# A change to a kernel

A Trainium2 kernel in Tile. Each change is traced through the code before it is run; then its result is given, and at the end why.

## The inputs

From the reference program:

~~~python
kernel_name = 'mk_hybrid_d2_jaxref_r8_1fa5bc'
~~~

The reference program's inputs, by name, type and shape:

~~~text
L0_attn_a_x: float32 [32, 256, 128]
L0_attn_a_ln_gamma: float32 [128]
L0_attn_a_ln_beta: float32 [128]
L0_attn_a_in_w_f: float32 [512, 128]
L0_attn_a_conv_w_f: float32 [256, 1, 4]
L0_attn_a_conv_b_f: float32 [256]
L0_attn_a_xp_w_f: float32 [40, 256]
L0_attn_a_dtp_w_f: float32 [256, 8]
L0_attn_a_dtp_b_f: float32 [256]
L0_attn_a_A_log_f: float32 [256, 16]
L0_attn_a_D_f: float32 [256]
L0_attn_a_out_w_f: float32 [128, 256]
L0_attn_a_in_w_b: float32 [512, 128]
L0_attn_a_conv_w_b: float32 [256, 1, 4]
L0_attn_a_conv_b_b: float32 [256]
L0_attn_a_xp_w_b: float32 [40, 256]
L0_attn_a_dtp_w_b: float32 [256, 8]
L0_attn_a_dtp_b_b: float32 [256]
L0_attn_a_A_log_b: float32 [256, 16]
L0_attn_a_D_b: float32 [256]
L0_attn_a_out_w_b: float32 [128, 256]
L0_attn_a_proj_w: float32 [128, 256]
L0_attn_a_proj_b: float32 [128]
L0_attn_b_A: float32 [128, 128]
L0_attn_b_B: float32 [128, 128]
L0_attn_b_C: float32 [128, 128]
L0_attn_b_gamma: float32 [128]
L0_attn_b_beta: float32 [128]
L0_ffn_dw_kernel: float32 [128, 1, 3]
L0_ffn_dw_bias: float32 [128]
L0_ffn_pw_w: float32 [128, 128]
L0_ffn_pw_b: float32 [128]
L0_ffn_router_w: float32 [8, 128]
L0_ffn_router_b: float32 [8]
L0_ffn_expert_w: float32 [8, 128, 128]
L0_ffn_expert_b: float32 [8, 128]
L0_ffn_out_w: float32 [128, 128]
L0_ffn_out_b: float32 [128]
L0_ffn_norm_w: float32 [128]
L0_ffn_ff_down_w: float32 [32, 128]
L0_ffn_ff_down_b: float32 [32]
L0_ffn_ff_up_w: float32 [128, 32]
L0_ffn_ff_up_b: float32 [128]
L1_attn_a_qkv_w: float32 [128, 384]
L1_attn_a_qkv_b: float32 [384]
L1_attn_a_rq_w: float32 [128, 32]
L1_attn_a_rq_b: float32 [32]
L1_attn_a_rkv_w: float32 [128, 64]
L1_attn_a_rkv_b: float32 [64]
L1_attn_a_rout_w: float32 [32, 128]
L1_attn_a_rout_b: float32 [128]
L1_attn_a_out_w: float32 [128, 128]
L1_attn_a_out_b: float32 [128]
L1_attn_a_gl_w: float32 [8, 1]
L1_attn_a_gr_w: float32 [8, 1]
L1_attn_b_Wq: float32 [128, 128]
L1_attn_b_Wk: float32 [128, 128]
L1_attn_b_Wv: float32 [128, 128]
L1_attn_b_Wo: float32 [128, 128]
L1_ffn_ln_gamma: float32 [128]
L1_ffn_ln_beta: float32 [128]
L1_ffn_router_w: float32 [128, 8]
L1_ffn_gate_up_w: float32 [8, 128, 1024]
L1_ffn_down_w: float32 [8, 512, 128]
L1_ffn_shared_gate_up_w: float32 [128, 256]
L1_ffn_shared_down_w: float32 [128, 128]
~~~

## The kernel

This version passes the check below. Parts that the changes do not touch are left out, as marked.

~~~python
from contextlib import ExitStack
import ml_dtypes
import numpy as np
import concourse.bacc as bacc
import concourse.bass as bass
import concourse.tile as tile
from concourse import mybir
from concourse._compat import with_exitstack
from concourse.bass_utils import run_bass_kernel_spmd
F32 = mybir.dt.float32
BF16 = mybir.dt.bfloat16
AF = mybir.ActivationFunctionType
ALU = mybir.AluOpType
AX = mybir.AxisListType
PSUM = bass.MemoryType.PSUM
P = 128
B, L = 32, 256
NT = B * L
CH = 512
NCH = NT // CH
DI, DS, DTR, DCONV = 256, 16, 8, 4
E = 8
H, HD = 16, 8
LH, NLAT = 4, 64
FF = 512
NEG = -1.0e30
SCALE = float(1.0 / np.sqrt(HD))
# ... lines 28 to 49 left out
def spaced(w, x):
    w = np.asarray(w)
    out = np.zeros((w.shape[0], 8, 16), np.float32)
    out[:, :, :HD] = w.reshape(w.shape[0], 2, 8, HD)[:, x]
    return out.reshape(w.shape[0], P)
def pack_inputs(i):
    mam, com, att, row, taps = (Packed() for _ in range(5))
# ... lines 57 to 99 left out
    att.add("wv", i[p + "qkv_w"][:, 2 * P :])
    row.add("bv", i[p + "qkv_b"][2 * P :].reshape(1, -1))
    att.add("rq", i[p + "rq_w"])
# ... lines 103 to 132 left out
def shape_constants():
    c = Packed()
    c.add("ident", np.eye(P, dtype=np.float32))
    c.add("center", np.eye(P, dtype=np.float32) - np.float32(1.0 / P))
    c.add("mean", np.full((P, 1), 1.0 / P, np.float32))
    c.add("mhalf", np.full((P, 4), -0.5, np.float32))
# ... lines 139 to 141 left out
    par = (feat[:, None] // 16) % 2 == np.arange(2)[None]
    c1.add("par", par.astype(np.float32))
    c1.add("ninth", (feat[:, None] % 16 == HD).astype(np.float32))
# ... lines 145 to 151 left out
    c1.add("lheads", (np.arange(32)[:, None] // HD == np.arange(LH)[None]).astype(np.float32))
    rv = np.zeros((P, 2, 32), np.float32)
    for pr in range(2):
        for j in range(2):
            h = 2 * pr + j
            rv[j * NLAT : (j + 1) * NLAT, pr, h * HD : (h + 1) * HD] = 1.0
    c1.add("rvmask", rv)
    half = HD // 2
    inv = np.float32(10000.0) ** (-np.arange(half, dtype=np.float32) * np.float32(2.0) / np.float32(HD))
    ang = (np.arange(L, dtype=np.float32)[:, None] * inv[None]).astype(np.float32)
# ... lines 162 to 165 left out
    c1.add("cosq", cos * SCALE)
    c1.add("sinq", sin * SCALE)
# ... lines 168 to 170 left out
    k = np.arange(L)[None]
    def add_mask(allowed, reps):
        return np.tile(np.where(allowed, 0.0, NEG), (1, reps))
    q1 = q + P
    first = (k < q)[:, :P]
    window = (k < q1) & (k >= q1 - P) & (k >= 1)
    lat = np.arange(NLAT)[None]
    kk, qq = np.arange(P)[:, None], np.arange(L)[None]
    before = np.where(qq < P, kk < qq, (kk >= qq - P) & (kk >= 1))
    masks = np.concatenate(
        [
            np.eye(P),
            add_mask(first, 4),
            add_mask(window, 2),
            add_mask(before, 2),
            add_mask((kk < qq)[:, :P], 4),
            add_mask((k <= q)[:, :P], 4),
            add_mask((kk <= qq)[:, :P], 4),
            add_mask(lat < q // 4, LH),
            add_mask(lat < q1 // 4, LH),
# ... lines 191 to 193 left out
    return c, c1, masks
@with_exitstack
def hybrid_kernel(ctx: ExitStack, tc, x_d, out_d, d, packs):
    nc = tc.nc
    mam, com, att, row, tap, cst, cst1 = (packs[k] for k in ("mam", "com", "att", "row", "tap", "cst", "cst1"))
    keep = ctx.enter_context(tc.tile_pool(name="keep", bufs=1))
    xs = [keep.tile([P, CH], F32, name=f"x{c}") for c in range(NCH)]
# ... lines 201 to 204 left out
    for c in range(NCH):
        nc.sync.dma_start(xs[c], x_d[:, c * CH : (c + 1) * CH])
    nc.scalar.dma_start(row_t, d["row"].partition_broadcast(P))
    late_t = {}
    def K(name):
        return cst.view(cst_t, name) if name in cst.at else cst1.view(late_t["cst1"], name)
    def W(name):
        return com.view(com_t, name) if name in com.at else att.view(late_t["att"], name)
    def R(name):
        s, _, w = row.at[name]
        return row_t[:, s : s + w]
    ident = K("ident")
    def two(ap):
        return ap.rearrange("p (b t) -> p b t", b=2)
    def spread_rstd(pool, ps, sq, eps):
        vps = ps.tile([P, CH], F32, tag="m", name="vps")
        for t in range(4):
            nc.tensor.matmul(vps[:, t : t + 1], sq[:, t * P : (t + 1) * P], K("mean"), start=True, stop=True)
        var = pool.tile([P, 4], F32, tag="ln_var", name="var")
        nc.vector.tensor_scalar_add(var, vps[:, 0:4], eps)
        rstd = pool.tile([P, 4], F32, tag="ln_rstd", name="rstd")
        nc.gpsimd.tensor_tensor(rstd, var, K("mhalf"), ALU.pow)
        rb = ps.tile([P, CH], F32, tag="m", name="rb")
        for t in range(4):
            nc.tensor.matmul(
                rb[:, t * P : (t + 1) * P], rstd[:, t : t + 1].to_broadcast([P, P]), ident, start=True, stop=True
            )
        return rb
    def norm(pool, ps, src):
        cps = ps.tile([P, CH], F32, tag="m", name="cps")
        nc.tensor.matmul(cps, K("center"), src, start=True, stop=True)
        sq = pool.tile([P, CH], F32, tag="ln_sq", name="sq")
        nc.scalar.activation(sq, cps, AF.Square)
# ... lines 238 to 243 stand in the diff
    with ExitStack() as ph:
        wp = ph.enter_context(tc.tile_pool(name="mw", bufs=1))
        p1 = ph.enter_context(tc.tile_pool(name="m1", bufs=1))
        ps = ph.enter_context(tc.tile_pool(name="mps", bufs=2, space=PSUM))
        mam_t = wp.tile([P, mam.n], F32, name="mam_t")
        nc.scalar.dma_start(mam_t, d["mam"])
        tap_t = p1.tile([P, tap.n], F32, name="tap_t")
        nc.scalar.dma_start(tap_t, d["tap"].partition_broadcast(P))
        nc.gpsimd.dma_start(com_t, d["com"])
        def M(name):
            return mam.view(mam_t, name)
        wconv, A = {}, {}
        for s in "fb":
            wconv[s] = wp.tile([P, DCONV, DI], F32, name="wconv" + s)
            at, _, w = tap.at[s]
# ... lines 259 to 262 left out
            nc.scalar.activation(ea.rearrange("p h n -> p (h n)"), M("A_log" + s), AF.Exp)
# ... lines 264 to 266 left out
        xnp = p1.tile([P, B, L + 2 * PAD], F32, name="xnp")
        nc.gpsimd.memset(xnp[:, :, 0:PAD], 0.0)
        nc.gpsimd.memset(xnp[:, :, L + PAD : L + 2 * PAD], 0.0)
        with tc.tile_pool(name="mln", bufs=3) as lp:
            for c in range(NCH):
                xin = lp.tile([P, CH], F32, tag="xin", name="xin")
                layernorm(lp, ps, xs[c], xin)
                nc.gpsimd.tensor_add(xs[c], xs[c], xin)
                xc, rb = norm(lp, ps, xin)
                t = lp.tile([P, CH], F32, tag="ln_t", name="t")
                nc.vector.scalar_tensor_tensor(t, xc, M("g"), rb, ALU.mult, ALU.mult)
                nc.vector.tensor_scalar_add(xnp[:, 2 * c : 2 * c + 2, PAD : PAD + L], two(t), M("b"))
        p2 = ph.enter_context(tc.tile_pool(name="m2", bufs=2))
        p3 = ph.enter_context(tc.tile_pool(name="m3", bufs=3))
        for c in range(NCH):
            bb = slice(2 * c, 2 * c + 2)
            act, gate = {}, {}
            for s in "fb":
                act[s] = p2.tile([P, 2, CH], F32, tag="act" + s, name="act" + s)
                gate[s] = p2.tile([P, 2, CH], F32, tag="gate" + s, name="gate" + s, bufs=1)
                for h in range(2):
                    ips = ps.tile([P, CH], F32, tag="m", name="ips")
                    for j in range(DCONV):
                        at = j if s == "f" else 2 * PAD - j
                        nc.tensor.matmul(
                            ips,
                            wconv[s][:, j, h * P : (h + 1) * P],
                            xnp[:, bb, at : at + L],
# ... lines 295 to 297 left out
                    nc.scalar.activation(act[s][:, h, :], ips, AF.Silu, bias=M("conv_b" + s)[:, h : h + 1])
                    zps = ps.tile([P, CH], F32, tag="m", name="zps")
                    nc.tensor.matmul(
                        zps,
                        M("in_w" + s)[:, DI + h * P : DI + (h + 1) * P],
                        xnp[:, bb, PAD : PAD + L],
# ... lines 304 to 308 left out
            for s in "fb":
# ... lines 310 to 315 left out
                nc.scalar.copy(xdbl, dps[0:NX, :])
                delta = p2.tile([P, 2, CH], F32, tag="delta", name="delta")
                du = p2.tile([P, 2, CH], F32, tag="du", name="du")
                for h in range(2):
                    tps = ps.tile([P, CH], F32, tag="m", name="tps")
                    nc.tensor.matmul(
                        tps, M("dtp" + s)[:, h * P : (h + 1) * P], xdbl[0:DTR, :], start=True, stop=True
                    )
                    bias = M("dtp_b" + s)[:, h : h + 1]
                    pos = p2.tile([P, CH], F32, tag="sp_pos", name="pos", bufs=1)
                    nc.scalar.activation(pos, tps, AF.Relu, bias=bias)
                    u = p2.tile([P, CH], F32, tag="sp_u", name="u", bufs=1)
                    nc.scalar.activation(u, tps, AF.Abs, bias=bias)
                    nc.scalar.activation(u, u, AF.Exp, scale=-1.0)
# ... lines 330 to 339 left out
                for n in range(DS):
                    bps = ps.tile([P, CH], F32, tag="bc", name="bps")
                    nc.tensor.matmul(
                        bps, ident[0:NX, DTR + n : DTR + n + 1].to_broadcast([NX, P]), xdbl, start=True, stop=True
                    )
                    bsb = p3.tile([P, CH], F32, tag="bsb", name="bsb")
                    nc.scalar.copy(bsb, bps)
                    cps = ps.tile([P, CH], F32, tag="cc", name="cps")
                    nc.tensor.matmul(
                        cps,
                        ident[0:NX, DTR + DS + n : DTR + DS + n + 1].to_broadcast([NX, P]),
# ... lines 351 to 354 left out
                    for h in range(2):
                        dA = p3.tile([P, CH], F32, tag="dA", name="dA")
                        nc.scalar.activation(dA, delta[:, h, :], AF.Exp, scale=A[s][:, h, n : n + 1])
                        dBu = p3.tile([P, CH], F32, tag="dBu", name="dBu")
                        nc.gpsimd.tensor_mul(dBu, du[:, h, :], bsb)
                        hs = p3.tile([P, CH], F32, tag="hs", name="hs")
                        for b in range(2):
                            cut = slice(b * L, (b + 1) * L)
                            views = [t[:, cut] if s == "f" else t[:, cut][:, ::-1] for t in (hs, dA, dBu)]
                            nc.vector.tensor_tensor_scan(*views, 0.0, ALU.mult, ALU.add)
                        nc.vector.tensor_mul(hs, hs, cps)
                        nc.tensor.matmul(yps[h], ident, hs, start=(n == 0), stop=(n == DS - 1))
                y = p2.tile([P, 2, CH], F32, tag="y", name="y", bufs=1)
                for h in range(2):
                    nc.vector.scalar_tensor_tensor(
                        y[:, h, :], act[s][:, h, :], M("D" + s)[:, h : h + 1], yps[h], ALU.mult, ALU.add
# ... lines 371 to 377 left out
                nc.scalar.copy(ydir[s], ops)
            pw = M("proj").rearrange("p (h o) -> p h o", h=2)
            pps = ps.tile([P, CH], F32, tag="m", name="pps")
            for h, s in enumerate("fb"):
                nc.tensor.matmul(pps, pw[:, h, :], ydir[s], start=(h == 0), stop=(h == 1))
            nc.vector.scalar_tensor_tensor(xs[c], pps, M("proj_b"), xs[c], ALU.add, ALU.add)
    late = ctx.enter_context(tc.tile_pool(name="late", bufs=1))
    late_t["cst1"] = late.tile([P, cst1.n], F32, name="cst1_t")
    late_t["att"] = late.tile([P, att.n], F32, name="att_t")
    mask_t = late.tile([P, d["masks"].shape[1]], BF16, name="mask_t")
    nc.sync.dma_start(late_t["cst1"], d["cst1"])
    nc.sync.dma_start(late_t["att"], d["att"])
    nc.sync.dma_start(mask_t, d["masks"])
    identb = mask_t[:, 0:P]
    pwf = late.tile([P, 3, P], F32, name="pwf")
    pwb = late.tile([P, 1], F32, name="pwb")
    rqbs = late.tile([32, 1], F32, name="rqbs")
    with tc.tile_pool(name="prep", bufs=1, space=PSUM) as pp:
# ... lines 396 to 400 left out
    nc.vector.tensor_scalar_mul(rqbs, W("rq_b"), SCALE)
    def route(pool, ps, src, weight, bias):
        lps = ps.tile([P, CH], F32, tag="m", name="lps")
        for t in range(4):
            nc.tensor.matmul(
                lps[:, t * E : (t + 1) * E], src[:, t * P : (t + 1) * P], weight, start=True, stop=True
            )
        def new(tag, shape=(P, 4, E)):
            return pool.tile(list(shape), F32, tag="rt_" + tag, name="rt_" + tag)
        def wide(ap):
            return ap.unsqueeze(2).to_broadcast([P, 4, E])
        rev = K("rev").rearrange("p (t e) -> p t e", t=4)
        l3 = lps[:, 0 : 4 * E].rearrange("p (t e) -> p t e", t=4)
        lg = new("lg")
        if bias is None:
            nc.vector.tensor_copy(lg, l3)
        else:
            nc.vector.tensor_add(lg, l3, bias.unsqueeze(1).to_broadcast([P, 4, E]))
        def best(v, tag):
            top = new("top" + tag, (P, 4))
            nc.vector.tensor_reduce(top, v, AX.X, ALU.max)
# ... lines 422 to 425 left out
            nc.vector.tensor_reduce(first, eq, AX.X, ALU.max)
# ... lines 427 to 431 left out
        nc.vector.scalar_tensor_tensor(rest, one1, -3.0e38, lg, ALU.mult, ALU.add)
# ... lines 433 to 436 left out
        nc.scalar.activation(th, gap, AF.Tanh, scale=0.5)
        w1, w2 = new("w1", (P, 4)), new("w2", (P, 4))
        nc.vector.tensor_scalar(w1, th, -0.5, 0.5, ALU.mult, ALU.add)
        nc.vector.tensor_scalar(w2, th, 0.5, 0.5, ALU.mult, ALU.add)
# ... lines 441 to 445 left out
    def spread_weight(ps, rw, e, bufs):
        wps = ps.tile([P, CH], F32, tag="w", name="wps", bufs=bufs)
        for t in range(4):
            nc.tensor.matmul(
                wps[:, t * P : (t + 1) * P], rw[:, t, e : e + 1].to_broadcast([P, P]), ident, start=True, stop=True
            )
        return wps
    def l0_ffn():
        with ExitStack() as ph:
            p2 = ph.enter_context(tc.tile_pool(name="f0", bufs=2))
            p3 = ph.enter_context(tc.tile_pool(name="f0b", bufs=3))
            ps = ph.enter_context(tc.tile_pool(name="f0ps", bufs=2, space=PSUM))
            exp_w = W("exp_w").rearrange("p (e o) -> p e o", e=E)
            for c in range(NCH):
                x = xs[c]
                xp = p2.tile([P, 2, L + 2], F32, tag="xp", name="xp")
                nc.gpsimd.memset(xp[:, :, 0:2], 0.0)
                xin = xp[:, :, 2 : L + 2]
                xc, rb = norm(p2, ps, x)
                nc.vector.tensor_mul(xin, two(xc), two(rb))
                cps = ps.tile([P, CH], F32, tag="e", name="cps")
                for j in range(3):
                    nc.tensor.matmul(cps, pwf[:, j, :], xp[:, :, j : j + L], start=(j == 0), stop=(j == 2))
                x1 = p2.tile([P, CH], F32, tag="x1", name="x1")
                nc.scalar.activation(x1, cps, AF.Silu, bias=pwb)
                nc.gpsimd.tensor_add(two(x1), two(x1), xin)
                rw = route(p2, ps, x1, W("rt0"), R("rt0_b"))
                comb = p2.tile([P, CH], F32, tag="comb", name="comb")
                for e in range(E):
                    eps = ps.tile([P, CH], F32, tag="e", name="eps")
                    nc.tensor.matmul(eps, exp_w[:, e, :], x1, start=True, stop=True)
                    ye = p3.tile([P, CH], F32, tag="ye", name="ye")
                    nc.scalar.activation(ye, eps, AF.Silu, bias=W("exp_b")[:, e : e + 1])
# ... lines 479 to 488 left out
                sq = p2.tile([P, CH], F32, tag="ln_sq", name="sq")
                nc.scalar.activation(sq, t, AF.Square)
                rr = spread_rstd(p2, ps, sq, 1e-6)
                hh = p2.tile([P, CH], F32, tag="hh", name="hh")
                nc.vector.scalar_tensor_tensor(hh, t, W("norm_w"), rr, ALU.mult, ALU.mult)
# ... lines 494 to 496 left out
                nc.scalar.activation(gl, dps[0:32, :], AF.Gelu, bias=W("ffd_b"))
# ... lines 498 to 501 left out
    def rnn():
        with ExitStack() as ph:
            p1 = ph.enter_context(tc.tile_pool(name="r1", bufs=1))
            p2 = ph.enter_context(tc.tile_pool(name="r2", bufs=2))
            ps = ph.enter_context(tc.tile_pool(name="rps", bufs=2, space=PSUM))
            xin = p1.tile([P, B, L], F32, name="xin")
            hs = p1.tile([P, L, B], F32, name="hs")
            for c in range(NCH):
                xc, rb = norm(p2, ps, xs[c])
                nc.vector.tensor_mul(xin[:, 2 * c : 2 * c + 2, :], two(xc), two(rb))
            G = CH // B
            for g in range(L // G):
                hps = ps.tile([P, G, B], F32, tag="h", name="hps")
                nc.tensor.matmul(
                    hps,
                    W("rnnB"),
                    xin[:, :, g * G : (g + 1) * G].rearrange("p b t -> p t b"),
                    start=True,
                    stop=False,
                    skip_group_check=True,
                )
                for j in range(G):
                    t = g * G + j
                    if t:
                        nc.tensor.matmul(
                            hps[:, j, :], W("rnnA"), hs[:, t - 1, :], start=False, stop=True, skip_group_check=True
                        )
                    nc.scalar.activation(hs[:, t, :], hps[:, j, :], AF.Tanh)
            for c in range(NCH):
                bb = slice(2 * c, 2 * c + 2)
                yps = ps.tile([P, CH], F32, tag="y", name="yps")
                nc.tensor.matmul(yps, W("rnnC"), hs[:, :, bb].rearrange("p t b -> p b t"), start=True, stop=True)
                o = p2.tile([P, CH], F32, tag="o", name="o")
                nc.vector.tensor_add(two(o), two(yps), xin[:, bb, :])
                xc, rb = norm(p2, ps, o)
# ... lines 537 to 599 stand in the diff
            for b in range(2):
# ... lines 601 to 682 stand in the diff
            v = pool.tile([P, H, 32], F32, name=f"vb{n}")
            nc.gpsimd.memset(v, 0.0)
            pair = v.rearrange("p (g i) f -> p g (i f)", i=2)
            for at in (HD, 32 + 16 + HD):
                nc.gpsimd.memset(pair[:, :, at : at + 1], 1.0)
            vbs.append(v)
        for n in range(4):
            m = pool.tile([P, 2 * P], F32, name=f"nm{n}")
            nc.gpsimd.memset(m, 0.0)
            nms.append(m)
        def of(c):
            k = 4 * (c % 2)
            return [vbs[k : k + 2], vbs[k + 2 : k + 4]], [nms[0:2], nms[2:4]]
        return of
    def project_values(ps, src, weight, bias, vb):
        for j in range(2):
            vps = ps.tile([P, CH], F32, tag="m", name="vps")
            nc.tensor.matmul(vps[:, 0:P], src[:, j * P : (j + 1) * P], weight, start=True, stop=True)
            flat = vb[j].rearrange("p h f -> p (h f)")
            diag = bass.AP(flat.tensor, flat.offset, [list(flat.ap[0]), [64, 8], [48, 2], [1, HD]])
            v3 = vps[:, 0:P].rearrange("p (g i f) -> p g i f", g=8, i=2)
            if bias is None:
                nc.vector.tensor_copy(diag, v3)
            else:
                nc.vector.tensor_add(diag, v3, bias.rearrange("p (g i f) -> p g i f", g=8, i=2))
    mo = P
    m_first, m_window, m_before, m_firstT, m_causal, m_causalT, m_lat = (
        mask_t[:, mo + n * 512 : mo + (n + 1) * 512] for n in range(7)
    )
    masks_a = (m_first, m_window, m_before, m_firstT)
    masks_b = (m_causal, m_causal[:, 0:L], m_causalT[:, 0:L], m_causalT)
    def l1_attn_a():
        with ExitStack() as ph:
            p1 = ph.enter_context(tc.tile_pool(name="a1", bufs=1))
            p2 = ph.enter_context(tc.tile_pool(name="a2", bufs=2))
# ... lines 718 to 780 stand in the diff
                        pool8[:, b, :, :].rearrange("p j l -> p (j l)"),
                        W("rkv")[:, 32:64],
                        start=True,
                        stop=True,
                    )
                    rv = p2.tile([P, 32], F32, tag="rv", name="rv")
                    nc.vector.scalar_tensor_tensor(rv, vps[:, 0:32], 0.25, R("rv_b"), ALU.mult, ALU.add)
                    rvb = p2.tile([P, 2, 32], F32, tag="rvb", name="rvb")
                    nc.gpsimd.tensor_mul(
                        rvb,
# ... lines 791 to 852 stand in the diff
            p2 = ph.enter_context(tc.tile_pool(name="c2", bufs=2))
# ... lines 854 to 868 stand in the diff
                            nc.vector.tensor_mul(two(dst), two(rps), K(tab).unsqueeze(1).to_broadcast([P, 2, L]))
                        if n == "q":
# ... lines 871 to 896 stand in the diff
            p3 = ph.enter_context(tc.tile_pool(name="g3", bufs=3))
            ps = ph.enter_context(tc.tile_pool(name="gps", bufs=2, space=PSUM))
            wp = ph.enter_context(tc.tile_pool(name="gw", bufs=1))
            gu, dn = [], []
            for e in range(E):
                gu.append(wp.tile([P, 2 * FF], F32, name=f"gu{e}"))
                dn.append(wp.tile([P, FF // P, P], F32, name=f"dn{e}"))
                nc.sync.dma_start(gu[e], d["gu"][:, e, :])
                nc.sync.dma_start(dn[e], d["dn"][:, e, :, :])
            for c in range(NCH):
                x = xs[c]
                xin = p2.tile([P, CH], F32, tag="xin", name="xin")
                layernorm(p2, ps, x, xin)
                xc, rb = norm(p2, ps, xin)
                xn = p2.tile([P, CH], F32, tag="xn", name="xn")
                nc.vector.scalar_tensor_tensor(xn, xc, W("f1_g"), rb, ALU.mult, ALU.mult)
# ... lines 913 to 915 left out
                def block(wg, wu, wd, xu, start, stop):
# ... lines 917 to 920 left out
                    s = p3.tile([P, CH], F32, tag="s", name="s")
                    nc.vector.tensor_scalar(s, g_ps, -10.0, 10.0, ALU.max, ALU.min)
                    nc.scalar.activation(s, s, AF.Silu)
                    hh = p3.tile([P, CH], F32, tag="hh", name="hh")
# ... lines 925 to 950 left out
def kernel(**inputs):
    i = {k: np.asarray(v) for k, v in inputs.items()}
    mam, com, att, row, tap, gu, dn = pack_inputs(i)
    cst, cst1, masks = shape_constants()
    arrays = {
# ... lines 956 to 965 left out
        "masks": np.ascontiguousarray(masks),
    }
    nc = bacc.Bacc("TRN2", target_bir_lowering=False, num_devices=1)
    d = {
        n: nc.dram_tensor(f"in_{n}", a.shape, BF16 if n == "masks" else F32, kind="ExternalInput").ap()
# ... lines 971 to 978 left out
    return np.ascontiguousarray(y.T).reshape(B, L, P)
~~~

## The check

Each version is built for the chip and then run in the instruction-level simulator with its race detector on. The run must end, and the outputs must be finite and agree with the reference within bounds. A version can fail by a data race, a semaphore race, a deadlock, NaN or inf, wrong values, a read of memory that it has not written, or a refusal by the build. The simulator fills memory that was never written with NaN and refuses most reads of bytes that still belong to an earlier tile. Tile gives a tile its slot at its first write; tiles of one tag take their slots in the order in which the code first writes them, while other ready work may be reordered; a deadlock over slots is found when the kernel is built. The race detector takes semaphore waits and drains, with what follows from them, as order. Queue order serves between TensorE's matmuls and transposes, except in the row-tile case below; on another engine it does not order a compute instruction's write after an earlier compute instruction's read, whatever the distance. It also counts as data races, when nothing orders them, two engines on one PSUM bank and 32-partition quadrant, reads included; two matmuls from different row tiles of one tiling mode into one bank and quadrant; and two Pool instructions in which different Q7 cores both read or both write the same 16 partitions, the cores being counted from each operand's start partition. A wait on an engine's compute instruction covers its earlier compute instructions. Most reads of SBUF or PSUM bytes last written under another tensor's name are refused, padding included.

## Change 1, to the kernel above

~~~diff
--- before.py
+++ after.py
@@ -238,6 +238,29 @@
         xc = pool.tile([P, CH], F32, tag="ln_xc", name="xc")
         nc.scalar.copy(xc, cps)
         return xc, spread_rstd(pool, ps, sq, 1e-5)
+    def layernorm_steps(pool, ps, src, out):
+        cps = ps.tile([P, CH], F32, tag="m", name="cps")
+        nc.tensor.matmul(cps, K("center"), src, start=True, stop=True)
+        sq = pool.tile([P, CH], F32, tag="ln_sq", name="sq", bufs=1)
+        nc.scalar.activation(sq, cps, AF.Square)
+        xc = pool.tile([P, CH], F32, tag="ln_xc", name="xc", bufs=1)
+        nc.scalar.copy(xc, cps)
+        yield
+        vps = ps.tile([P, CH], F32, tag="m", name="vps")
+        for t in range(4):
+            nc.tensor.matmul(vps[:, t : t + 1], sq[:, t * P : (t + 1) * P], K("mean"), start=True, stop=True)
+        var = pool.tile([P, 4], F32, tag="ln_var", name="var")
+        nc.vector.tensor_scalar_add(var, vps[:, 0:4], 1e-5)
+        rstd = pool.tile([P, 4], F32, tag="ln_rstd", name="rstd")
+        nc.gpsimd.tensor_tensor(rstd, var, K("mhalf"), ALU.pow)
+        yield
+        rb = ps.tile([P, CH], F32, tag="m", name="rb")
+        for t in range(4):
+            nc.tensor.matmul(
+                rb[:, t * P : (t + 1) * P], rstd[:, t : t + 1].to_broadcast([P, P]), ident, start=True, stop=True
+            )
+        nc.vector.tensor_mul(out, xc, rb)
+        yield
     def layernorm(pool, ps, src, out):
         xc, rb = norm(pool, ps, src)
         nc.vector.tensor_mul(out, xc, rb)
@@ -537,63 +560,83 @@
                 y = p2.tile([P, CH], F32, tag="yo", name="y")
                 nc.vector.scalar_tensor_tensor(y, xc, W("rnn_g"), rb, ALU.mult, ALU.mult)
                 nc.vector.scalar_tensor_tensor(xs[c], y, W("rnn_b"), xs[c], ALU.add, ALU.add)
-    def attend(pools, c, qT, kT, kb, qm, vbs, nms, masks, out):
+    def pipeline(make, every):
+        active, c, n = [], 0, 0
+        while c < NCH or active:
+            if c < NCH and n % every == 0:
+                active.append(make(c))
+                c += 1
+            n += 1
+            for g in list(active):
+                if next(g, "end") == "end":
+                    active.remove(g)
+    T = 4
+    def rows(r):
+        return slice(32 * r, 32 * r + 32)
+    def add_mask(o, m, start=False):
+        nc.tensor.matmul(o, identb, m, start=start, stop=not start, skip_group_check=True)
+    def halfmask(o, m, low):
+        o3 = o.rearrange("p (j k) -> p j k", j=2)
+        if m.shape[1] == CH:
+            add_mask(o, m)
+        else:
+            add_mask(o3[:, :, 0:P] if low else o3[:, :, P:L], m.rearrange("p (j k) -> p j k", j=2))
+    def by_parity(pool, src, tag):
+        t = pool.tile([P, 2, CH], F32, tag=tag, name=tag)
+        for j in range(2):
+            nc.vector.tensor_scalar_mul(t[:, j, :], src, K("par")[:, j : j + 1])
+        return t
+    def attend(pools, qT, kT, kb, values, nms, masks, out):
         p2, p3, ps = pools
         m_q0, m_q1, m_k0, m_k1 = masks
-        T = 4
-        def rows(r):
-            return slice(32 * r, 32 * r + 32)
-        def add_mask(o, m, start=False):
-            nc.tensor.matmul(o, identb, m, start=start, stop=not start, skip_group_check=True)
-        def halfmask(o, m, low):
-            o3 = o.rearrange("p (j k) -> p j k", j=2)
-            if m.shape[1] == CH:
-                add_mask(o, m)
-            else:
-                add_mask(o3[:, :, 0:P] if low else o3[:, :, P:L], m.rearrange("p (j k) -> p j k", j=2))
-        def bank(name):
-            return ps.tile([P, CH], F32, tag="s", name=name, bufs=4)
+        def bank(tag):
+            return ps.tile([P, CH], F32, tag=tag, name=tag, bufs=3 if tag == "s" else 2)
         for b in range(2):
             q0, q1 = slice(b * L, b * L + P), slice(b * L + P, (b + 1) * L)
             cut = slice(b * L, (b + 1) * L)
             n0, n1 = (t.rearrange("p (x h f) -> p x h f", x=2, h=8)[:, :, :, HD] for t in nms[b])
-            s0 = [bank("s0") for _ in range(T)]
-            for r in range(T):
-                add_mask(s0[r], m_q0, start=True)
-            for x in range(2):
-                for r in range(T):
-                    nc.tensor.matmul(
-                        s0[r][:, x * L : (x + 1) * L],
-                        qT[x][rows(r), q0],
-                        kb[x][rows(r), :, q0],
-                        start=False,
-                        stop=True,
-                        skip_group_check=True,
-                    )
-            for r in range(T):
-                nc.vector.tensor_reduce(
-                    n0[:, :, 2 * r : 2 * r + 2],
-                    s0[r].rearrange("p (x j k) -> p x j k", x=2, j=2),
-                    AX.X,
-                    ALU.max,
-                    negate=True,
-                )
-            for x in range(2):
-                s1 = [bank("s1") for _ in range(T)]
-                for r in range(T):
-                    nc.tensor.matmul(
-                        s1[r], qT[x][rows(r), q1], kb[x][rows(r), :, cut], start=True, stop=False, skip_group_check=True
-                    )
-                for r in range(T):
-                    halfmask(s1[r], m_q1, False)
-                for r in range(T):
+            for half in range(2):
+                for r in (2 * half, 2 * half + 1):
+                    s0 = bank("s")
+                    add_mask(s0, m_q0, start=True)
+                    for x in range(2):
+                        nc.tensor.matmul(
+                            s0[:, x * L : (x + 1) * L],
+                            qT[x][rows(r), q0],
+                            kb[x][rows(r), :, q0],
+                            start=False,
+                            stop=True,
+                            skip_group_check=True,
+                        )
                     nc.vector.tensor_reduce(
-                        n1[:, x, 2 * r : 2 * r + 2],
-                        s1[r].rearrange("p (j k) -> p j k", j=2),
+                        n0[:, :, 2 * r : 2 * r + 2],
+                        s0.rearrange("p (x j k) -> p x j k", x=2, j=2),
                         AX.X,
                         ALU.max,
                         negate=True,
                     )
+                yield
+            for x in range(2):
+                for half in range(2):
+                    for r in (2 * half, 2 * half + 1):
+                        s1 = bank("s")
+                        nc.tensor.matmul(
+                            s1,
+                            qT[x][rows(r), q1],
+                            kb[x][rows(r), :, cut],
+                            start=True,
+                            stop=False,
+                            skip_group_check=True,
+                        )
+                        halfmask(s1, m_q1, False)
+                        nc.vector.tensor_reduce(
+                            n1[:, x, 2 * r : 2 * r + 2],
+                            s1.rearrange("p (j k) -> p j k", j=2),
+                            AX.X,
+                            ALU.max,
+                            negate=True,
+                        )
+                    yield
         qb = []
         for x in range(2):
             nt = ps.tile([P, CH], F32, tag="m", name="nt")
@@ -601,82 +644,89 @@
                 for j in range(2):
                     at = b * L + j * P
                     nc.tensor.transpose(nt[:, at : at + P], nms[b][j][:, x * P : (x + 1) * P], ident)
-            t = p2.tile([P, 2, CH], F32, tag=f"qb{x}", name=f"qb{x}")
-            for j in range(2):
-                nc.vector.scalar_tensor_tensor(
-                    t[:, j, :], nt, K("par")[:, j : j + 1], qm[x][:, j, :], ALU.mult, ALU.add
-                )
-            qb.append(t)
-        av = [ps.tile([P, CH], F32, tag=f"av{x}", name=f"av{x}", bufs=1) for x in range(2)]
+            qn = p2.tile([P, CH], F32, tag="qn", name="qn", bufs=1)
+            nc.vector.tensor_add(qn, nt, qT[x])
+            qb.append(by_parity(p2, qn, f"qb{x}"))
+            yield
+        vbs = []
         for b in range(2):
-            k0, k1 = slice(b * L, b * L + P), slice(b * L + P, (b + 1) * L)
-            cut = slice(b * L, (b + 1) * L)
-            e0 = []
-            for x in range(2):
-                t0 = [bank("t0") for _ in range(T)]
-                for r in range(T):
-                    nc.tensor.matmul(
-                        t0[r], kT[x][rows(r), k0], qb[x][rows(r), :, cut], start=True, stop=False, skip_group_check=True
-                    )
-                for r in range(T):
-                    halfmask(t0[r], m_k0, True)
-                e = p3.tile([P, T, 2, L], F32, tag="e", name=f"e0{x}", bufs=4)
-                for r in range(T):
-                    nc.scalar.activation(e[:, r], t0[r].rearrange("p (j k) -> p j k", j=2), AF.Exp)
-                e0.append(e)
-            t1 = [bank("t1") for _ in range(T)]
-            for r in range(T):
-                add_mask(t1[r], m_k1, start=True)
-            for x in range(2):
-                for r in range(T):
-                    nc.tensor.matmul(
-                        t1[r][:, x * L : (x + 1) * L],
-                        kT[x][rows(r), k1],
-                        qb[x][rows(r), :, k1],
-                        start=False,
-                        stop=True,
-                        skip_group_check=True,
-                    )
-            e1 = p3.tile([P, T, 2, 2, P], F32, tag="e", name="e1", bufs=4)
-            for r in range(T):
-                nc.scalar.activation(e1[:, r], t1[r].rearrange("p (x j k) -> p x j k", x=2, j=2), AF.Exp)
-            for x in range(2):
+            vbs.append(values(b))
+            yield
+        avs = []
+        for x in range(2):
+            av = ps.tile([P, CH], F32, tag="av", name="av", bufs=1)
+            for b in range(2):
+                k0, cut = slice(b * L, b * L + P), slice(b * L, (b + 1) * L)
+                e0 = p3.tile([P, T, 2, L], F32, tag="e", name="e0", bufs=3)
+                for half in range(2):
+                    for r in (2 * half, 2 * half + 1):
+                        t0 = bank("t")
+                        nc.tensor.matmul(
+                            t0,
+                            kT[x][rows(r), k0],
+                            qb[x][rows(r), :, cut],
+                            start=True,
+                            stop=False,
+                            skip_group_check=True,
+                        )
+                        halfmask(t0, m_k0, True)
+                        nc.scalar.activation(e0[:, r], t0.rearrange("p (j k) -> p j k", j=2), AF.Exp)
+                    yield
                 for i in range(2):
                     for r in range(T):
                         nc.tensor.matmul(
-                            av[x][rows(r), cut],
+                            av[rows(r), cut],
                             vbs[b][0][:, 8 * x + 2 * r + i, :],
-                            e0[x][:, r, i, :],
+                            e0[:, r, i, :],
                             start=(i == 0),
                             stop=False,
                             skip_group_check=True,
                             tile_position=(0, 32 * r),
                         )
+            e1 = p3.tile([P, T, 2, 2, P], F32, tag="e", name="e1", bufs=3)
+            for half in range(2):
+                for r in (2 * half, 2 * half + 1):
+                    t1 = bank("t")
+                    add_mask(t1, m_k1, start=True)
+                    for b in range(2):
+                        k1 = slice(b * L + P, (b + 1) * L)
+                        nc.tensor.matmul(
+                            t1[:, b * L : (b + 1) * L],
+                            kT[x][rows(r), k1],
+                            qb[x][rows(r), :, k1],
+                            start=False,
+                            stop=True,
+                            skip_group_check=True,
+                        )
+                    nc.scalar.activation(e1[:, r], t1.rearrange("p (b j k) -> p b j k", b=2, j=2), AF.Exp)
+                yield
+            for b in range(2):
                 for i in range(2):
                     for r in range(T):
                         nc.tensor.matmul(
-                            av[x][rows(r), k1],
+                            av[rows(r), b * L + P : (b + 1) * L],
                             vbs[b][1][:, 8 * x + 2 * r + i, :],
-                            e1[:, r, x, i, :],
+                            e1[:, r, b, i, :],
                             start=False,
                             stop=(i == 1),
                             skip_group_check=True,
                             tile_position=(0, 32 * r),
                         )
-        avs = []
-        for x in range(2):
             t = p2.tile([P, CH], F32, tag=f"avs{x}", name=f"avs{x}", bufs=1)
-            nc.scalar.copy(t, av[x])
+            nc.scalar.copy(t, av)
             avs.append(t)
+            yield
         dps = ps.tile([P, CH], F32, tag="m", name="dps")
         for x in range(2):
             nc.tensor.matmul(dps, K(f"den{x}"), avs[x], start=(x == 0), stop=(x == 1))
         rden = p2.tile([P, CH], F32, tag="rden", name="rden", bufs=1)
         nc.vector.reciprocal(rden, dps)
+        yield
         ops = ps.tile([P, CH], F32, tag="m", name="ops")
         for x in range(2):
             nc.tensor.matmul(ops, K(f"pack{x}"), avs[x], start=(x == 0), stop=(x == 1))
         nc.vector.tensor_mul(out, ops, rden)
+        yield
     def attention_buffers(pool):
         vbs, nms = [], []
         for n in range(8):
@@ -718,63 +768,37 @@
             p3 = ph.enter_context(tc.tile_pool(name="a3", bufs=2))
             ps = ph.enter_context(tc.tile_pool(name="aps", bufs=2, space=PSUM))
             buffers = attention_buffers(p1)
-            bq, bk = p1.tile([P, 2, 3], F32, name="bq"), p1.tile([P, 2, 3], F32, name="bk")
-            sq = p1.tile([P, 2], F32, name="sq")
-            par = K("par")
-            nc.vector.tensor_scalar_mul(sq, par, SCALE)
+            bq, bk = p1.tile([P, 2], F32, name="bq"), p1.tile([P, 2], F32, name="bk")
             for y in range(2):
-                nc.vector.tensor_scalar_mul(bq[:, y, 0:1], W(f"abq{y}"), SCALE)
-                nc.vector.tensor_add(bk[:, y, 0:1], W(f"abk{y}"), K("ninth"))
-                for t in (bq, bk):
-                    nc.vector.tensor_scalar_mul(t[:, y, 1:3], par, t[:, y, 0:1])
-            for c in range(NCH):
-                x = xs[c]
-                xin = p2.tile([P, CH], F32, tag="xin", name="xin")
-                layernorm(p2, ps, x, xin)
-                qT, kT, kb, qm = [], [], [], []
-                for y in range(2):
-                    for n, full, half, bias in (("q", qT, qm, bq), ("k", kT, kb, bk)):
-                        pps = ps.tile([P, CH], F32, tag="m", name="pps")
-                        nc.tensor.matmul(pps, W(f"a{n}{y}"), xin, start=True, stop=True)
-                        t = p2.tile([P, CH], F32, tag=f"{n}T{y}", name=f"{n}T{y}", bufs=1 if n == "q" else 2)
-                        nc.scalar.activation(
-                            t, pps, AF.Identity, bias=bias[:, y, 0:1], scale=SCALE if n == "q" else 1.0
-                        )
-                        full.append(t)
-                        t = p2.tile([P, 2, CH], F32, tag=f"{n}h{y}", name=f"{n}h{y}", bufs=1)
-                        for j in range(2):
-                            by = (sq if n == "q" else par)[:, j : j + 1]
-                            nc.vector.tensor_scalar(t[:, j, :], pps, by, bias[:, y, 1 + j : 2 + j], ALU.mult, ALU.add)
-                        half.append(t)
+                nc.vector.tensor_scalar_mul(bq[:, y : y + 1], W(f"abq{y}"), SCALE)
+                nc.vector.tensor_add(bk[:, y : y + 1], W(f"abk{y}"), K("ninth"))
+            def latents(xin, lat):
                 pool4 = p2.tile([P, 2 * NLAT], F32, tag="pool4", name="pool4")
                 nc.vector.tensor_reduce(pool4, xin.rearrange("p (l f) -> p l f", f=4), AX.X, ALU.add)
                 pool8 = p2.tile([P, 2, 2, NLAT], F32, tag="pool8", name="pool8")
                 nc.gpsimd.tensor_copy(
                     pool8, pool4.rearrange("p (b l) -> p b l", b=2).unsqueeze(2).to_broadcast([P, 2, 2, NLAT])
                 )
+                rps = ps.tile([P, CH], F32, tag="m", name="rps")
+                nc.tensor.matmul(rps[0:32, :], W("rq"), xin, start=True, stop=True)
+                rq = p2.tile([32, CH], F32, tag="rq", name="rq", bufs=1)
+                nc.scalar.activation(rq, rps[0:32, :], AF.Identity, bias=rqbs, scale=SCALE)
+                yield
                 kps = ps.tile([P, CH], F32, tag="m", name="kps")
                 nc.tensor.matmul(kps[0:32, 0 : 2 * NLAT], W("rkv")[:, 0:32], pool4, start=True, stop=True)
                 rk = p2.tile([32, 2 * NLAT], F32, tag="rk", name="rk")
                 nc.scalar.activation(rk, kps[0:32, 0 : 2 * NLAT], AF.Identity, bias=W("rk_b"), scale=0.25)
-                rps = ps.tile([P, CH], F32, tag="m", name="rps")
-                nc.tensor.matmul(rps[0:32, :], W("rq"), xin, start=True, stop=True)
-                rq = p2.tile([32, CH], F32, tag="rq", name="rq", bufs=1)
-                nc.scalar.activation(rq, rps[0:32, :], AF.Identity, bias=rqbs, scale=SCALE)
-                local = p2.tile([P, CH], F32, tag="local", name="local")
-                lat = p2.tile([32, CH], F32, tag="lat", name="lat", bufs=1)
-                vbs, nms = buffers(c)
+                rkbs, rvbs = [], []
                 for b in range(2):
-                    project_values(ps, xin[:, b * L : (b + 1) * L], W("wv"), R("bv"), vbs[b])
-                attend((p2, p3, ps), c, qT, kT, kb, qm, vbs, nms, masks_a, local)
-                for b in range(2):
-                    cut = slice(b * L, (b + 1) * L)
-                    nc.gpsimd.memset(local[:, b * L : b * L + 1], 0.0)
                     rkb = p2.tile([32, LH, NLAT], F32, tag="rkb", name="rkb")
                     nc.gpsimd.tensor_mul(
                         rkb,
                         rk[:, b * NLAT : (b + 1) * NLAT].unsqueeze(1).to_broadcast([32, LH, NLAT]),
                         K("lheads").unsqueeze(2).to_broadcast([32, LH, NLAT]),
                     )
+                    rkbs.append(rkb)
+                yield
+                for b in range(2):
                     vps = ps.tile([P, CH], F32, tag="m", name="vps")
                     nc.tensor.matmul(
                         vps[:, 0:32],
@@ -791,62 +815,116 @@
                         rv.unsqueeze(1).to_broadcast([P, 2, 32]),
                         K("rvmask").rearrange("p (a f) -> p a f", a=2),
                     )
-                    sps = ps.tile([P, CH], F32, tag="s", name="sps", bufs=4)
+                    rvbs.append(rvb)
+                yield
+                def spread(ap):
+                    return ap.unsqueeze(2).to_broadcast([P, 2 * LH, NLAT])
+                prs, pts = [], []
+                for b in range(2):
+                    sps = ps.tile([P, CH], F32, tag="m", name="sps")
                     nc.tensor.matmul(sps, identb, m_lat, start=True, stop=False)
                     for j in range(2):
                         nc.tensor.matmul(
                             sps[:, j * L : (j + 1) * L],
                             rq[:, b * L + j * P : b * L + (j + 1) * P],
-                            rkb,
+                            rkbs[b],
                             start=False,
                             stop=(j == 1),
                         )
                     s3 = sps.rearrange("p (g l) -> p g l", l=NLAT)
                     nmax = p2.tile([P, 2 * LH], F32, tag="lnmax", name="nmax")
                     nc.vector.tensor_reduce(nmax, s3, AX.X, ALU.max, negate=True)
-                    pr = p2.tile([P, 2 * LH, NLAT], F32, tag="lpr", name="pr", bufs=1)
-                    def spread(ap):
-                        return ap.unsqueeze(2).to_broadcast([P, 2 * LH, NLAT])
+                    pr = p2.tile([P, 2 * LH, NLAT], F32, tag="lpr", name="pr")
                     nc.vector.tensor_add(pr, s3, spread(nmax))
                     nc.scalar.activation(pr, pr, AF.Exp)
+                    prs.append(pr)
+                    yield
+                for b in range(2):
+                    pr = prs[b]
                     den = p2.tile([P, 2 * LH], F32, tag="lden", name="den")
                     nc.vector.tensor_reduce(den, pr, AX.X, ALU.add)
                     nc.vector.reciprocal(den, den)
                     nc.gpsimd.tensor_mul(pr, pr, spread(den))
-                    tps = ps.tile([P, 2, L], F32, tag="s", name="tps", bufs=4)
+                    yield
+                for b in range(2):
+                    tps = ps.tile([P, 2, L], F32, tag="m", name="tps")
                     for j in range(2):
                         for a in range(2):
                             g = j * LH + 2 * a
                             nc.tensor.transpose(
                                 tps[:, a, j * P : (j + 1) * P],
-                                pr[:, g : g + 2, :].rearrange("p g l -> p (g l)"),
+                                prs[b][:, g : g + 2, :].rearrange("p g l -> p (g l)"),
                                 ident,
                             )
-                    pt = p2.tile([P, 2, L], F32, tag="lpt", name="pt", bufs=1)
-                    nc.vector.tensor_copy(pt, tps)
-                    lps = ps.tile([P, CH], F32, tag="m", name="lps")
+                    pt = p2.tile([P, 2, L], F32, tag="lpt", name="pt")
+                    nc.scalar.copy(pt, tps)
+                    pts.append(pt)
+                    yield
+                lps = ps.tile([P, CH], F32, tag="m", name="lps")
+                for b in range(2):
                     for a in range(2):
                         nc.tensor.matmul(
-                            lps[0:32, 0:L], rvb[:, a, :], pt[:, a, :], start=(a == 0), stop=(a == 1)
-                        )
-                    nc.scalar.copy(lat[:, cut], lps[0:32, 0:L])
-                    nc.gpsimd.memset(lat[:, b * L : b * L + 4], 0.0)
+                            lps[0:32, b * L : (b + 1) * L],
+                            rvbs[b][:, a, :],
+                            pts[b][:, a, :],
+                            start=(a == 0),
+                            stop=(a == 1),
+                        )
+                nc.scalar.copy(lat, lps[0:32, :])
+                nc.gpsimd.memset(two(lat)[:, :, 0:4], 0.0)
+                yield
+            def chunk(c):
+                x = xs[c]
+                xin = p2.tile([P, CH], F32, tag="xin", name="xin", bufs=3)
+                yield from layernorm_steps(p2, ps, x, xin)
+                qT, kT, kb = [], [], []
+                for y in range(2):
+                    for n, full, bias in (("q", qT, bq), ("k", kT, bk)):
+                        pps = ps.tile([P, CH], F32, tag="m", name="pps")
+                        nc.tensor.matmul(pps, W(f"a{n}{y}"), xin, start=True, stop=True)
+                        t = p2.tile([P, CH], F32, tag=f"{n}T{y}", name=f"{n}T{y}", bufs=2 if n == "q" else 3)
+                        nc.scalar.activation(
+                            t, pps, AF.Identity, bias=bias[:, y : y + 1], scale=SCALE if n == "q" else 1.0
+                        )
+                        full.append(t)
+                        if n == "k":
+                            kb.append(by_parity(p2, t, f"kb{y}"))
+                        yield
+                local = p2.tile([P, CH], F32, tag="local", name="local", bufs=1)
+                lat = p2.tile([32, CH], F32, tag="lat", name="lat", bufs=1)
+                side = latents(xin, lat)
+                vbs, nms = buffers(c)
+                def values(b):
+                    project_values(ps, xin[:, b * L : (b + 1) * L], W("wv"), R("bv"), vbs[b])
+                    return vbs[b]
+                for k, _ in enumerate(attend((p2, p3, ps), qT, kT, kb, values, nms, masks_a, local)):
+                    if k > 14:
+                        next(side, None)
+                    yield
+                for _ in side:
+                    yield
+                nc.gpsimd.memset(two(local)[:, :, 0:1], 0.0)
                 rps = ps.tile([P, CH], F32, tag="m", name="rps")
                 nc.tensor.matmul(rps, W("rout"), lat, start=True, stop=True)
                 rem = p2.tile([P, CH], F32, tag="rem", name="rem", bufs=1)
                 nc.scalar.activation(rem, rps, AF.Identity, bias=W("rout_b"))
+                yield
                 gps = ps.tile([P, CH], F32, tag="m", name="gps")
                 nc.tensor.matmul(gps, W("gl"), local, start=True, stop=False)
                 nc.tensor.matmul(gps, W("gr"), rem, start=False, stop=True)
                 gt = p2.tile([P, CH], F32, tag="gt", name="gt", bufs=1)
                 nc.scalar.activation(gt, gps, AF.Tanh, scale=0.5)
+                nc.gpsimd.tensor_sub(local, local, rem)
+                yield
                 nc.vector.tensor_scalar(gt, gt, 0.5, 0.5, ALU.mult, ALU.add)
-                nc.gpsimd.tensor_sub(local, local, rem)
                 nc.vector.tensor_mul(gt, gt, local)
-                nc.gpsimd.tensor_add(gt, gt, rem)
+                nc.vector.tensor_add(gt, gt, rem)
+                yield
                 ops = ps.tile([P, CH], F32, tag="m", name="ops")
                 nc.tensor.matmul(ops, W("aout"), gt, start=True, stop=True)
                 nc.vector.scalar_tensor_tensor(x, ops, W("aout_b"), x, ALU.add, ALU.add)
+                yield
+            pipeline(chunk, 16)
     def l1_attn_b():
         with ExitStack() as ph:
             p1 = ph.enter_context(tc.tile_pool(name="c1", bufs=1))
@@ -854,15 +932,15 @@
             p3 = ph.enter_context(tc.tile_pool(name="c3", bufs=2))
             ps = ph.enter_context(tc.tile_pool(name="cps", bufs=2, space=PSUM))
             buffers = attention_buffers(p1)
-            for c in range(NCH):
+            def chunk(c):
                 x = xs[c]
-                xin = p2.tile([P, CH], F32, tag="xin", name="xin")
-                layernorm(p2, ps, x, xin)
-                rot = {}
-                for n in "qk":
-                    for y in range(2):
-                        t = p2.tile([P, CH], F32, tag=f"rot{n}{y}", name=f"rot{n}{y}")
-                        u = p2.tile([P, CH], F32, tag="rot2", name="u", bufs=1)
+                xin = p2.tile([P, CH], F32, tag="xin", name="xin", bufs=3)
+                yield from layernorm_steps(p2, ps, x, xin)
+                rot, kb = {}, []
+                for y in range(2):
+                    for n in "qk":
+                        t = p2.tile([P, CH], F32, tag=f"rot{n}{y}", name=f"rot{n}{y}", bufs=2 if n == "q" else 3)
+                        u = p2.tile([P, CH], F32, tag="rot2", name="u")
                         for w, tab, dst in ((f"W{n}{y}", "cos" + n, t), (f"W{n}s{y}", "sin" + n, u)):
                             rps = ps.tile([P, CH], F32, tag="m", name="rps")
                             nc.tensor.matmul(rps, W(w), xin, start=True, stop=True)
@@ -871,26 +949,22 @@
                             nc.gpsimd.tensor_add(t, t, u)
                         else:
                             nc.vector.scalar_tensor_tensor(t, u, K("ninth"), t, ALU.add, ALU.add)
-                        half = p2.tile([P, 2, CH], F32, tag=f"half{n}{y}", name=f"half{n}{y}", bufs=1)
-                        for j in range(2):
-                            nc.scalar.activation(half[:, j, :], t, AF.Copy, scale=K("par")[:, j : j + 1])
-                        rot[n, y], rot[n, "half", y] = t, half
+                            kb.append(by_parity(p2, t, f"kb{y}"))
+                        rot[n, y] = t
+                        yield
                 o = p2.tile([P, CH], F32, tag="o", name="o")
                 vbs, nms = buffers(c)
-                for b in range(2):
+                def values(b):
                     project_values(ps, xin[:, b * L : (b + 1) * L], W("Wv"), None, vbs[b])
-                attend(
-                    (p2, p3, ps),
-                    c,
-                    *([rot[(*k, y)] for y in range(2)] for k in (("q",), ("k",), ("k", "half"), ("q", "half"))),
-                    vbs,
-                    nms,
-                    masks_b,
-                    o,
+                    return vbs[b]
+                yield from attend(
+                    (p2, p3, ps), *([rot[n, y] for y in range(2)] for n in "qk"), kb, values, nms, masks_b, o
                 )
                 ops = ps.tile([P, CH], F32, tag="m", name="ops")
                 nc.tensor.matmul(ops, W("Wo"), o, start=True, stop=True)
                 nc.vector.tensor_add(x, x, ops)
+                yield
+            pipeline(chunk, 16)
     def l1_ffn(last):
         with ExitStack() as ph:
             p2 = ph.enter_context(tc.tile_pool(name="g2", bufs=2))
~~~

### Trace

1. The diff in order.
 - `layernorm_steps`: a generator, with `ln_sq` and `ln_xc` at bufs=1 and PSUM tag "m".
 - `pipeline`: starts a chunk every 16 rounds.
 - Helpers: `rows`, `add_mask`, `halfmask` are hoisted and `by_parity` is new.
 - `attend` scores: tag "s" bufs=3, one bank per r.
 - `attend` qb: `qn` plus `by_parity`. Values are now projected inside `attend`.
 - `attend` exponent part: tag "t" bufs=2, `av` bufs=1 per x, `e` bufs=3, and `e1` now spans both b.
 - `l1_attn_a`: biases become [P, 2]; latents become a side generator; `chunk`.
 - `l1_attn_b`: `chunk`, with `rot` tags at 2 or 3 buffers.

2. PSUM banks per attention phase: "m" 2, "s" 3, "t" 2, "av" 1, total 8. That is the eight banks of a partition. The latents' `sps` and `tps` moved from "s" to "m", so no extra tag exists.

3. Slots under the pipeline. Segments of a chunk in `l1_attn_a`: layernorm 0-2, projections 3-6, `attend` 7-38, tail 39-42. The next chunk starts at this chunk's segment 16.
 - `xin` (3): written at 2, last read at 22; the next writes are at 18 and 34.
 - `qT0` (2): 3 to 19, next at 19.
 - `kT1` (3): 6 to 35, next at 22 and 38.
 - `kb0` (2): 4 to 18.
 - `qb1` (2): 20 to 35, next at 36.
 - `avs0` (1): 29 to 38, next at 45.
 - `lat` (1): 31 to 39, next at 47.
 - `local` (1): 38 to 41, next at 54.
 
 No tile needs a slot whose holder is read later in code than that slot's supply allows. Every "m" tile is written and drained inside one segment. No cycle over slots appears.

4. Fixed buffers. `nms` is shared by all chunks: written at segments 7-18 and read at 19-20, while the next chunk writes it at 23. `vbs` alternates by c%2: written at 21-22, last read at 36, and written for c+2 at 53. Old contents are not read for a wrong chunk.

5. Row tiles. In `s0` the full-array mask opens the bank, then x=0 and x=1 both use `rows(r)` of the same r. In `t1`, b=0 and b=1 likewise share `rows(r)`. Two different row tiles of the 32-row mode therefore never meet in one bank. A reused slot waits for the reduce or Exp that read it.

6. Query side. `qn = nt + qT[x]`, then multiplied by each `par` column. Previously `nt*par + qm`, where `qm` was the masked q. These are algebraically the same. `tensor_add(qn, nt, qT[x])` has one PSUM input, which VectorE allows. The bias for `kb` is carried by masking the finished `t`, ninth row included; the values are as before.

7. Written bits in `av`. Does the new order keep the accumulation? For one x, one bank `av[P, 512]`, quadrant r:
 - b=0: `av[rows(r), 0:256]`, e0, i=0 with `start=(i == 0)` True; i=1 adds.
 - b=1: `av[rows(r), 256:512]`, e0, i=0 with start True again, into the same bank and quadrant.
 - then e1 for b=0: `av[rows(r), b * L + P : (b + 1) * L]`, columns 128:256, `start=False`.
 
 The Trainium skill's PSUM page says a first matmul clears the bits of the whole 2 KiB bank over the written quadrants, whichever columns it writes, and leaves the data. So b=1's start clears the bits on columns 0:256. The e1 matmul of b=0, i=0, finds columns 128:256 clear and overwrites; i=1 adds to that. The k0 contribution to queries 128..255 of b=0 is lost.

8. Was that so before? The old loop ran, inside each b, e0 for both x and then e1 with `start=False`, before b=1's start. b=0 was complete when its bits were cleared, so only the new interleaving exposes the clear. `skip_group_check=True` keeps the group check off these calls. All are TensorE matmuls issued in code order, and the e1 operands come later than e0, so the sequence holds. Columns 384:512 of b=1 keep their bits and accumulate properly.

9. What value results? In `l1_attn_a`, `m_k1` is `m_firstT`, from `add_mask((kk < qq)[:, :P], 4)`. For local query 0, that is query 128, `kk < 0` holds for no key, so every k1 key gets -1e30. The running maximum of query 128 comes from `m_window` (`k >= q1 - P`, `k >= 1`, k < 128), so it is finite for keys 1..127 and the negated maximum in `qn` does not cancel -1e30. Exp therefore gives exactly 0 for all k1 keys. After the overwrite, column 128 of `av` is 0 in the value rows and in the ones row.

10. Following column 128: `avs` is 0 there and `dps = den0·avs0 + den1·avs1` is 0. `den` lies in left-out lines, but any finite matrix times a zero column is 0. `nc.vector.reciprocal(rden, dps)` gives inf, and `nc.vector.tensor_mul(out, ops, rden)` is 0 times inf, a NaN. The only memset on `local` covers `[:, :, 0:1]`, query 0 of each b, so query 128 remains. It enters `gps`, `gt`, `aout` and `xs[c]`. Queries 129..255 of b=0 are finite but wrong, and attention B has the same defect with a causal mask that keeps the diagonal.

11. Latents. `lps` uses start at a=0 for b=0, finishes with a=1, then starts b=1. b=0 is complete before the clear, so this place is harmless. The two `sps` are separate tiles, each opened by one mask matmul.

12. Forecast. Slots, banks and row tiles show no fault. The clear of b=0's bits by b=1's start happens in every chunk on every schedule. Its first visible sign should be a zero denominator at query 128 in attention A, hence inf and NaN, ahead of the merely wrong values in its neighbours.

Verdict before the run: it produces NaN or inf (chance of passing: 7 in 100).

### Result

The version produced NaN or inf.

~~~text
NonfiniteError: rden_23562 has 128 nonfinite elements, 0.1953125%
~~~

## Trying a fix

Steps 7 and 10 found it: the 128 nonfinite elements of `rden_23562`, 0.1953125% of [128, 512], are one column, as step 10's query 128 predicts. Each bank and quadrant of `av` needs one start, at b=0, i=0; `lps` is harmless, as step 11 says.

~~~diff
--- before.py
+++ after.py
@@ -679,5 +679,5 @@
                             vbs[b][0][:, 8 * x + 2 * r + i, :],
                             e0[:, r, i, :],
-                            start=(i == 0),
+                            start=(b == 0 and i == 0),
                             stop=False,
                             skip_group_check=True,
~~~

The start of b=0 clears the written bits of the whole bank in quadrant r, so the first matmul of b=1 finds columns 256:512 clear and overwrites, while columns 0:256 keep their bits and `e1` adds. No tile, bank or order changes. What remains is a second fault behind the NaN, in attention B or in the overlapped chunks; the slot and row-tile counts show none, so a pass is likely. Chance of passing: 90 in 100.

The patched version passed the check.

The pass confirms that a single start per bank and quadrant keeps the sums; the patched version was not run on a chip. The patch cures the fault and gives up no overlap and no part of the change. The try's "needs one start" is too strong: two starts also serve if b=0's sums are complete before b=1's start. The edit in shared `attend` covers attention B.

## Why change 1 failed

The deciding rule is on the Trainium skill's PSUM page: a first matmul clears the written bits of its whole bank over the quadrants it writes, and a later matmul without the flag overwrites where a bit is clear. Before the change, b=0 was complete in both `av` banks before b=1's start. The page records the clear as measured on trn2, so a chip would lose the same sums.

The trace in hindsight. The forecast was right and by the true cause. Step 7 decided it, and steps 9 and 10 turned the lost sum into a single column.

One entry in step 3 is false: "`kb0` (2): 4 to 18". In b=1 the segments are s0 13-14, x=0 15-16, x=1 17-18, so `kb0` is last read at 16; `kb1` lasts until 18. The slot finding stands, since the tag's next writes are at 20 and 36. Step 8 is loose on the old order: inside each b the `av` matmuls ran e0 and then e1 for x=0, and then the same for x=1. Its conclusion stands.

Step 10's zero `dps` passes through the left-out `den` matrices, but it needs only their finiteness. The failing run's 128 nonfinite elements are as many as one column over 128 partitions holds, which fits query 128; the message gives only the count and names no column, so the try's "are one column" is an inference. The wrong values in columns 129..255 and the same defect in attention B were not shown by it. The trace named no separate second fault, and the patched version's pass shows none behind the NaN.

To carry over. When a change reorders matmuls of several column groups that share one PSUM bank and quadrant, list every start in issue order and check that no group that has already begun still has an accumulating matmul to come when another group's start is issued.
